# Two-layer GNN kernel in hand-synchronised Bass: the turn of the graph product back into node rows and the layout that the following normalisation reads

A Trainium2 kernel in raw Bass, reviewed for correctness before it was run.

## The reference

~~~python
import numpy as np
import jax
import jax.numpy as jnp
def _softmax(x, axis=-1):
    return jax.nn.softmax(x, axis=axis)
def _gelu(x):
    return jax.nn.gelu(x, approximate=True)
def _silu(x):
    return jax.nn.silu(x)
def _sigmoid(x):
    return jax.nn.sigmoid(x)
def _layernorm(x, axis=-1, eps=1e-05):
    m = jnp.mean(x, axis=axis, keepdims=True)
    v = jnp.var(x, axis=axis, keepdims=True)
    return (x - m) / jnp.sqrt(v + eps)
def _scatter_add(tgt, idx, src, axis=0):
    return tgt.at[idx].add(src)
def _segment_sum(src, seg, n):
    return jax.ops.segment_sum(src, seg, n)
kernel_name = 'mk_adj_preln_d2_adj_r2_941539'
def setup_inputs(seed: int=0):
    np.random.seed(seed)
    _w = jnp.asarray
    def _rec_inputs():
        import jax
        import jax.numpy as jnp
        _gk = jax.random.key(seed)
        x = 0.0001732 + 1 * jax.random.normal(jax.random.fold_in(_gk, 1), (5120, 64), jnp.float32)
        _w = (1.0 + jnp.arange(5120, dtype=jnp.float32)) ** (-0.5)
        _w = _w / _w.mean()
        _pij = jnp.clip(0.00078125 * _w[:, None] * _w[None, :], 0.0, 1.0)
        _a = jax.random.uniform(jax.random.fold_in(_gk, 2), (5120, 5120)) < _pij
        _af = _a.astype(jnp.float32)
        _af = _af * jax.random.uniform(jax.random.fold_in(_gk, 3), (5120, 5120), jnp.float32, 0.05, 0.02)
        adj = _af
        return (x, adj)
    x, adj = _rec_inputs()
    def _L0_gnn_setup():
        import jax, jax.numpy as jnp
        import numpy as np
        N_USERS = 2048
        N_ITEMS = 3072
        EMB = 64
        LN_EPS = 1e-05
        key = jax.random.key(seed)
        ks = jax.random.split(key, 10)
        N = N_USERS + N_ITEMS
        ego = jax.random.normal(ks[0], (N, EMB), jnp.float32)
        adj = (jax.random.uniform(ks[1], (N, N), jnp.float32) < 0.01).astype(jnp.float32) * 0.02
        xav = float(np.sqrt(6.0 / (EMB + EMB)))
        W_u = jax.random.uniform(ks[2], (EMB, EMB), jnp.float32, -xav, xav)
        W_i = jax.random.uniform(ks[3], (EMB, EMB), jnp.float32, -xav, xav)
        diag_u = jax.random.uniform(ks[4], (N_USERS,), jnp.float32, 0.99, 1.01)
        diag_i = jax.random.uniform(ks[5], (N_ITEMS,), jnp.float32, 0.99, 1.01)
        par_u = jax.random.uniform(ks[6], (2,), jnp.float32, 0.0, 0.99)
        par_i = jax.random.uniform(ks[7], (2,), jnp.float32, 0.0, 0.99)
        ln_gamma = jnp.ones((EMB,), jnp.float32)
        ln_beta = jnp.zeros((EMB,), jnp.float32)
        return {'ego_embeddings': ego, 'adj': adj, 'W_u': W_u, 'diag_u': diag_u, 'par_u': par_u, 'W_i': W_i, 'diag_i': diag_i, 'par_i': par_i, 'ln_gamma': ln_gamma, 'ln_beta': ln_beta}
    _L0_gnn_all = _L0_gnn_setup()
    _L0_gnn_in = {k: v for k, v in _L0_gnn_all.items() if k in ('W_u', 'diag_u', 'par_u', 'W_i', 'diag_i', 'par_i', 'ln_gamma', 'ln_beta')}
    del _L0_gnn_all
    def _L1_gnn_setup():
        import jax, jax.numpy as jnp
        import numpy as np
        N, D = (6144, 64)
        def _ggc(x, adj, W, wih, whh, bih, bhh):
            m = adj @ (x @ W)
            gi = m @ wih.T + bih
            gh = x @ whh.T + bhh
            i_r, i_z, i_n = jnp.split(gi, 3, axis=-1)
            h_r, h_z, h_n = jnp.split(gh, 3, axis=-1)
            r = jax.nn.sigmoid(i_r + h_r)
            z = jax.nn.sigmoid(i_z + h_z)
            n = jnp.tanh(i_n + r * h_n)
            return (1.0 - z) * n + z * x
        key = jax.random.key(seed)
        ks = jax.random.split(key, 8)
        s = 1.0 / np.sqrt(D)
        return {'x': jax.random.normal(ks[0], (N, D), jnp.float32), 'adj': jax.random.uniform(ks[1], (N, N), jnp.float32), 'W1': jax.random.normal(ks[2], (D, D), jnp.float32) * s, 'wih1': jax.random.normal(ks[3], (3 * D, D), jnp.float32) * s, 'whh1': jax.random.normal(ks[4], (3 * D, D), jnp.float32) * s, 'bih1': jnp.zeros((3 * D,), jnp.float32), 'bhh1': jnp.zeros((3 * D,), jnp.float32), 'W2': jax.random.normal(ks[5], (D, D), jnp.float32) * s, 'wih2': jax.random.normal(ks[6], (3 * D, D), jnp.float32) * s, 'whh2': jax.random.normal(ks[7], (3 * D, D), jnp.float32) * s, 'bih2': jnp.zeros((3 * D,), jnp.float32), 'bhh2': jnp.zeros((3 * D,), jnp.float32)}
    _L1_gnn_all = _L1_gnn_setup()
    _L1_gnn_in = {k: v for k, v in _L1_gnn_all.items() if k in ('W1', 'wih1', 'whh1', 'bih1', 'bhh1', 'W2', 'wih2', 'whh2', 'bih2', 'bhh2')}
    del _L1_gnn_all
    return {'x': x, 'adj': adj, 'L0_gnn_W_u': _L0_gnn_in['W_u'], 'L0_gnn_diag_u': _L0_gnn_in['diag_u'], 'L0_gnn_par_u': _L0_gnn_in['par_u'], 'L0_gnn_W_i': _L0_gnn_in['W_i'], 'L0_gnn_diag_i': _L0_gnn_in['diag_i'], 'L0_gnn_par_i': _L0_gnn_in['par_i'], 'L0_gnn_ln_gamma': _L0_gnn_in['ln_gamma'], 'L0_gnn_ln_beta': _L0_gnn_in['ln_beta'], 'L1_gnn_W1': _L1_gnn_in['W1'], 'L1_gnn_wih1': _L1_gnn_in['wih1'], 'L1_gnn_whh1': _L1_gnn_in['whh1'], 'L1_gnn_bih1': _L1_gnn_in['bih1'], 'L1_gnn_bhh1': _L1_gnn_in['bhh1'], 'L1_gnn_W2': _L1_gnn_in['W2'], 'L1_gnn_wih2': _L1_gnn_in['wih2'], 'L1_gnn_whh2': _L1_gnn_in['whh2'], 'L1_gnn_bih2': _L1_gnn_in['bih2'], 'L1_gnn_bhh2': _L1_gnn_in['bhh2']}
def reference(x, adj, L0_gnn_W_u, L0_gnn_diag_u, L0_gnn_par_u, L0_gnn_W_i, L0_gnn_diag_i, L0_gnn_par_i, L0_gnn_ln_gamma, L0_gnn_ln_beta, L1_gnn_W1, L1_gnn_wih1, L1_gnn_whh1, L1_gnn_bih1, L1_gnn_bhh1, L1_gnn_W2, L1_gnn_wih2, L1_gnn_whh2, L1_gnn_bih2, L1_gnn_bhh2):
    import jax
    import jax.numpy as jnp
    def _L0_gnn_ref(ego_embeddings, adj, W_u, diag_u, par_u, W_i, diag_i, par_i, ln_gamma, ln_beta):
        import jax, jax.numpy as jnp
        import numpy as np
        N_USERS = 2048
        N_ITEMS = 3072
        EMB = 64
        LN_EPS = 1e-05
        nu = diag_u.shape[0]
        res = ego_embeddings
        ego_u = ego_embeddings[:nu]
        ego_i = ego_embeddings[nu:]
        u = par_u[0] * par_u[1] * (diag_u[:, None] * ego_u @ W_u) + ego_u
        i = par_i[0] * par_i[1] * (diag_i[:, None] * ego_i @ W_i) + ego_i
        e = jnp.concatenate([u, i], axis=0)
        h = adj @ (adj.T @ e)
        mu = jnp.mean(h, axis=-1, keepdims=True)
        var = jnp.var(h, axis=-1, keepdims=True)
        out = (h - mu) * jax.lax.rsqrt(var + LN_EPS) * ln_gamma + ln_beta + res
        return out
    def _L1_gnn_ref(x, adj, W1, wih1, whh1, bih1, bhh1, W2, wih2, whh2, bih2, bhh2):
        import jax, jax.numpy as jnp
        import numpy as np
        N, D = (6144, 64)
        def _ggc(x, adj, W, wih, whh, bih, bhh):
            m = adj @ (x @ W)
            gi = m @ wih.T + bih
            gh = x @ whh.T + bhh
            i_r, i_z, i_n = jnp.split(gi, 3, axis=-1)
            h_r, h_z, h_n = jnp.split(gh, 3, axis=-1)
            r = jax.nn.sigmoid(i_r + h_r)
            z = jax.nn.sigmoid(i_z + h_z)
            n = jnp.tanh(i_n + r * h_n)
            return (1.0 - z) * n + z * x
        h = jax.nn.relu(_ggc(x, adj, W1, wih1, whh1, bih1, bhh1))
        return jax.nn.relu(_ggc(h, adj, W2, wih2, whh2, bih2, bhh2))
    h = jnp.maximum(_layernorm(x, axis=-1), 0.0)
    x = x + _L0_gnn_ref(h, adj, L0_gnn_W_u, L0_gnn_diag_u, L0_gnn_par_u, L0_gnn_W_i, L0_gnn_diag_i, L0_gnn_par_i, L0_gnn_ln_gamma, L0_gnn_ln_beta)
    h = jnp.maximum(_layernorm(x, axis=-1), 0.0)
    x = x + _L1_gnn_ref(h, adj, L1_gnn_W1, L1_gnn_wih1, L1_gnn_whh1, L1_gnn_bih1, L1_gnn_bhh1, L1_gnn_W2, L1_gnn_wih2, L1_gnn_whh2, L1_gnn_bih2, L1_gnn_bhh2)
    return x
_drawn_inputs = setup_inputs
def setup_inputs(seed=0):
    import zlib
    import numpy as np
    out = dict(_drawn_inputs(seed))
    spreads = {'L0_gnn_ln_gamma': (1.0, 0.2),
     'L0_gnn_ln_beta': (0.0, 0.1),
     'L1_gnn_bih1': (0.0, 0.8),
     'L1_gnn_bhh1': (0.0, 0.8),
     'L1_gnn_bih2': (0.0, 0.433),
     'L1_gnn_bhh2': (0.0, 0.8)}
    factors = {'L0_gnn_diag_u': 8.0,
     'L0_gnn_W_i': 3.029,
     'L0_gnn_diag_i': 8.0,
     'L1_gnn_W1': 4.684,
     'L1_gnn_wih1': 4.384,
     'L1_gnn_W2': 3.708,
     'L1_gnn_wih2': 3.712}
    for name, (base, spread) in spreads.items():
        noise = np.random.default_rng([zlib.crc32(name.encode()), seed]).standard_normal(out[name].shape)
        drawn = base * np.exp(spread * noise) if base else spread * noise
        out[name] = jnp.asarray(drawn.astype(out[name].dtype))
    for name, factor in factors.items():
        out[name] = (out[name] * factor).astype(out[name].dtype)
    return out
~~~

## The kernel before

This version failed with a data race:

~~~text
PsumBankConflict: PSUM bank conflict (core 0): PE WRITE(ps) and the earlier PE WRITE(ps) both use PSUM bank 6, partitions 0-31, and nothing orders them: the earlier instruction is PE instruction #3733 and engine PE is only synchronized with PE instructions through #3729. PSUM collision: two Tensor Engine matmuls from different row tiles (stationary operands at SBUF partitions 0 and 64, tiling mode 64x128) write the same PSUM bank quadrant (partitions 0-127 and 0-127) without ordering. The PE array runs different row tiles of one tiling mode concurrently; on trn2 this is NRT error 1004 (PSUM_COLLISION) at 4 or more fp32 columns per matmul and silently wrong sums at 1-2 columns. Order the two with a semaphore wait, or put them on different banks. (neuron-cc's scheduler fences such pairs, in a pass concourse does not run; Tile serializes the accesses to each PSUM bank.)
Prior Instruction I-3445 :  PE Matmult out=[dt.float32@ps_set+3264:[[4096, 128], [1, 64]]] in=[dt.float32@ident_set:[[128, 64], [1, 64]], dt.float32@es_set+384:[[2560, 64], [1, 128]]] start_tensor_calc=True stop_tensor_calc=True tile_size=(64, 128) tile_position=(0, 0) 
Current Instruction I-3446 :  PE Matmult out=[dt.float32@ps_set+3328:[[4096, 128], [1, 64]]] in=[dt.float32@ident_set+8256:[[128, 64], [1, 64]], dt.float32@es_set+163840:[[2560, 64], [1, 128]]] start_tensor_calc=True stop_tensor_calc=True tile_size=(64, 128) tile_position=(64, 0) 
Prior Instruction Traceback:
  File 
~~~

~~~python
from contextlib import ExitStack
import concourse.bass as bass
from concourse import mybir
F32 = mybir.dt.float32
ALU = mybir.AluOpType
ACT = mybir.ActivationFunctionType
AX = mybir.AxisListType
P = 128
D = 64
N = 5120
G = N // P
CACHED = 4
BLK = 512
GB = BLK // P
NR = N // BLK
NK = (N - CACHED * P) // BLK
LN_EPS = 1e-5
USER_GROUPS = 16
PAIRS = 5
NSTAGE = 4
NTURN = 3
def plan_sweeps():
    steps, chunks = [], []
    for t in range(2 * NR):
        R = t % NR
        if t < NR:
            ks = [k for k in range(NK) if k != R - 1]
            items = ks + ["cached"] + ([R - 1] if R > 0 else [])
        else:
            items = list(range(R, NK)) + ["cached"]
        gates_at = 0
        rows_at = max(0, min(4, len(items) - 2))
        for i, item in enumerate(items):
            if item == "cached":
                steps.append(("cached", t, R))
            else:
                steps.append(("chunk", len(chunks), t, R, item, i == 0))
                chunks.append((R, item))
            if t > 0 and i == gates_at:
                steps.append(("gates", t - 1))
            if t > 0 and i == rows_at:
                steps.append(("rows", t - 1))
                if 1 < t <= NR:
                    steps.append(("second", t - 1))
    steps += [("gates", 2 * NR - 1), ("rows", 2 * NR - 1)]
    return steps, chunks
def skewed(stages, counts):
    order = [(kind, stage, i - lag) for i in range(PAIRS + max(s[2] for s in stages))
             for kind, stage, lag in stages if 0 <= i - lag < PAIRS]
    at = {}
    for engine, (start, per) in counts.items():
        n = start
        for step in order:
            if step[:2] in per:
                n += per[step[:2]]
                at[(engine,) + step] = n
        at[engine] = n
    return order, at
DVE_SETUP = 7
PE_SETUP = 2
SETUP, setup_at = skewed(
    [("norm", "a", 0), ("norm", "b", 1), ("norm", "c", 2), ("turn", "", 2), ("keep", "", 2), ("prod", "", 3),
     ("e", "", 3)],
    {"dve": (DVE_SETUP, {("norm", "a"): 3, ("norm", "b"): 1, ("norm", "c"): 2, ("e", ""): 2}),
     "act": (0, {("norm", "a"): 1, ("norm", "b"): 1, ("norm", "c"): 1, ("keep", ""): 1}),
     "pe": (PE_SETUP, {("turn", ""): 1, ("prod", ""): 1})})
MIDDLE, mid_at = skewed(
    [("hrows", "", 0), ("norm1", "a", 0), ("norm1", "b", 1), ("norm1", "c", 2), ("norm2", "a", 3), ("norm2", "b", 4),
     ("norm2", "c", 5), ("turn", "", 5), ("keep", "", 5), ("y", "", 6), ("keep_y", "", 6)],
    {"dve": (0, {("norm1", "a"): 3, ("norm1", "b"): 1, ("norm1", "c"): 4, ("norm2", "a"): 3, ("norm2", "b"): 1,
                 ("norm2", "c"): 2, ("keep_y", ""): 1}),
     "act": (PAIRS, {("norm1", "a"): 1, ("norm1", "b"): 1, ("norm2", "a"): 1, ("norm2", "b"): 1,
                     ("norm2", "c"): 1, ("keep", ""): 4}),
     "pe": (0, {("hrows", ""): 1, ("turn", ""): 1, ("y", ""): 1})})
class Count:
    def __init__(self, sem):
        self.sem, self.n = sem, 0
    def up(self, instruction, by=1):
        self.n += by
        instruction.then_inc(self.sem, by)
        return self.n
def bass_two_layer_gnn(nc, x, adj, W_u, diag_u, par_u, W_i, diag_i, par_i, gamma, beta,
                       W1, wih1, whh1, bih1, bhh1, W2, wih2, whh2, bih2, bhh2, out):
    steps, chunks = plan_sweeps()
    POOL_X = 3 * PAIRS
    with ExitStack() as ctx:
        def sb(name, shape):
            return ctx.enter_context(nc.sbuf_tensor(name, shape, F32))
        def sem(name):
            return ctx.enter_context(nc.semaphore(name))
        at = sb("at", [P, CACHED, N])
        arena = sb("arena", [P, 14336])
        xs = sb("xs", [P, G, D])
        es = sb("es", [P, G, D])
        y1 = sb("y1", [P, G, D])
        hs = sb("hs", [P, N])
        work = sb("work", [P, 5, BLK])
        outs = sb("outs", [P, 2, GB * D])
        ident = sb("ident", [P, P])
        twice = sb("twice", [P, D])
        w_ui = sb("w_ui", [D, 2, D])
        w_rz = sb("w_rz", [P, 2, P])
        w_n = sb("w_n", [P, 2, P])
        w_12 = sb("w_12", [P, 2, D])
        gam = sb("gam", [P, D])
        bet = sb("bet", [P, D])
        b_ih = sb("b_ih", [P, 2, 2])
        b_hh = sb("b_hh", [P, 2, 2])
        b_rz = sb("b_rz", [P, 2])
        par = sb("par", [P, 2, 2])
        parp = sb("parp", [P, 2])
        dT = sb("dT", [G, P])
        coef = sb("coef", [P, G])
        eps = sb("eps", [P, 1])
        stat = sb("stat", [P, PAIRS, 4, 8])
        zT = sb("zT", [P, P])
        zs = sb("zs", [P, 2, D])
        nat = arena[:, 0:2 * G * P].rearrange("p (s g c) -> p s g c", s=2, g=G)
        incoming = arena[:, 0:NSTAGE * 2048].rearrange("p (s f) -> p s f", s=NSTAGE)
        turned = arena[:, NSTAGE * 2048:(NSTAGE + NTURN) * 2048].rearrange("p (s j i) -> p s j i", s=NTURN, j=GB)
        raw = y1[:, 32:40, :].rearrange("p (w h) d -> p w h d", w=4)
        h0T = y1[:, 0:32, :].rearrange("p (s g) d -> p s (g d)", s=2)
        hT = es[:].rearrange("p g d -> p (g d)")
        y2 = es
        scratch = [hs[:, :].rearrange("p (s f) -> p s f", s=10),
                   arena[:, NSTAGE * 2048:NSTAGE * 2048 + 5120].rearrange("p (s f) -> p s f", s=10)]
        ps = ctx.enter_context(nc.psum_tensor("ps", [P, 8, BLK], F32))
        Z_BANK, TP_BANK = 5, 6
        s_x = sem("x_loaded")
        s_w = sem("weights_loaded")
        s_idg = sem("identity_on_pool")
        s_id = sem("identity_ready")
        s_dve = sem("dve_steps")
        s_dve2 = sem("dve_mid_steps")
        s_act = sem("act_steps")
        s_act2 = sem("act_mid_steps")
        s_pe = sem("pe_setup_steps")
        s_pe2 = sem("pe_mid_steps")
        s_pool = sem("pool_steps")
        s_nat = [sem(f"block_loaded_{i}") for i in range(2)]
        s_tp = sem("transposes_done")
        s_ta = sem("transposes_kept_by_act")
        s_tv = sem("transposes_kept_by_dve")
        s_zT = sem("z_transposed_done")
        s_zc = sem("z_transposed_copied")
        s_zn = sem("z_rows_done")
        s_z = sem("z_ready")
        s_p2 = sem("block_product_done")
        s_stage = [sem(f"chunk_loaded_{i}") for i in range(NSTAGE)]
        s_turn = sem("chunk_transposed")
        s_used = sem("chunk_used")
        s_m1 = sem("product_done")
        s_mt = sem("upper_half_moved")
        s_m = sem("product_kept")
        s_g = sem("gates_done")
        s_rz = sem("sigmoid_done")
        s_u = sem("tanh_input_ready")
        s_n = sem("tanh_done")
        s_hv = sem("new_state_ready")
        s_h = sem("new_state_kept")
        s_r = sem("rows_done")
        s_y = sem("rows_kept")
        s_m2t = sem("second_upper_half_moved")
        s_m2k = sem("second_product_kept")
        s_gd = sem("gate_steps")
        s_out = [sem(f"stored_{i}") for i in range(2)]
        weight_loads = [
            (dT[0:USER_GROUPS, :], diag_u.rearrange("(g p) -> g p", p=P)),
            (dT[USER_GROUPS:G, :], diag_i.rearrange("(g p) -> g p", p=P)),
            (par[:, 0, :], par_u.partition_broadcast(P)),
            (par[:, 1, :], par_i.partition_broadcast(P)),
            (w_ui[:, 0, :], W_u), (w_ui[:, 1, :], W_i),
            (gam[:], gamma.partition_broadcast(P)), (bet[:], beta.partition_broadcast(P)),
            (w_12[D:P, 0, :], W1), (w_12[D:P, 1, :], W2),
        ]
        for w, m in enumerate((wih1, whh1, wih2, whh2)):
            weight_loads += [(raw[:, w, 0, :], m[0:P, :]), (raw[0:D, w, 1, :], m[P:3 * D, :])]
        for l, (bi, bh) in enumerate(((bih1, bhh1), (bih2, bhh2))):
            weight_loads += [
                (b_ih[:, l, 0:1], bi[0:P].rearrange("(p o) -> p o", o=1)),
                (b_hh[:, l, 0:1], bh[0:P].rearrange("(p o) -> p o", o=1)),
                (b_ih[D:P, l, 1:2], bi[P:3 * D].rearrange("(p o) -> p o", o=1)),
                (b_hh[0:D, l, 1:2], bh[P:3 * D].rearrange("(p o) -> p o", o=1)),
            ]
        WEIGHTS_IN = 16 * len(weight_loads)
        def pair(buf, c):
            return buf[:].rearrange("p (h g) d -> p h g d", h=2)[:, :, 4 * c:4 * c + 4, :]
        def eight(ap):
            return ap.rearrange("p (h g d) -> p h g d", h=2, g=4)
        def spread(col):
            return col.rearrange("p (h g o) -> p h g o", h=2, o=1).broadcast_to([P, 2, 4, D])
        def spread3(col):
            return col.rearrange("p (g o) -> p g o", o=1).broadcast_to([P, 8, D])
        def rows_of(row):
            return row.rearrange("p (g d) -> p g d", g=1).broadcast_to([P, 8, D])
        def group_of(c, i):
            return 4 * c + i if i < 4 else 20 + 4 * c + i - 4
        def in_group_order(R, natural):
            if R * GB >= G - CACHED:
                return natural.rearrange("p (q j b) -> p q j b", q=4, b=32)
            return natural.rearrange("p (j q b) -> p q j b", q=4, b=32)
        def quarters(ap):
            return ap.rearrange("p (q j b) -> p q j b", q=4, b=32)
        last_of = {s[2 if s[0] == "chunk" else 1]: s for s in steps if s[0] in ("chunk", "cached")}
        block = ctx.enter_context(nc.Block())
        @block.sync
        def _(sp):
            sp.dma_start(xs[:], x.rearrange("(g p) d -> p g d", p=P)).then_inc(s_x, 16)
            def load_block(col, slot):
                sp.dma_start(nat[:, slot], adj[:, bass.ds(col, P)].rearrange("(g p) c -> p g c", p=P)
                             ).then_inc(s_nat[slot], 16)
            load_block(0, 0)
            load_block(P, 1)
            with sp.Fori(1, G // 2) as pr:
                for i in range(2):
                    sp.wait_ge(s_zT, pr * 2 + (i - 1))
                    load_block(pr * (2 * P) + i * P, i)
            sp.wait_ge(s_zT, G)
            for n, (R, k) in enumerate(chunks):
                slot = n % NSTAGE
                if n >= NSTAGE:
                    sp.wait_ge(s_turn, n - NSTAGE + 1)
                rows = adj[R * BLK:(R + 1) * BLK, :].rearrange("(i a) c -> a i c", a=32)
                for q in range(4):
                    sp.dma_start(incoming[32 * q:32 * q + 32, slot].rearrange("p (i c) -> p i c", c=P),
                                 rows[:, :, k * BLK + q * P:k * BLK + (q + 1) * P]).then_inc(s_stage[slot], 16)
        @block.gpsimd
        def _(pool):
            own = Count(s_idg)
            n = own.up(nc.gpsimd.memset(ident[:], 0.0))
            pool.wait_ge(s_idg, n)
            nc.gpsimd.affine_select(out=ident[:], in_=ident[:], compare_op=ALU.not_equal, fill=1.0, base=0,
                                    pattern=[[-1, P]], channel_multiplier=1).then_inc(s_id, 1)
            pool.wait_ge(s_w, WEIGHTS_IN)
            done = Count(s_pool)
            for c in range(PAIRS):
                pool.wait_ge(s_act, setup_at["act", "norm", "c", c])
                xv = pair(xs, c)
                n = done.up(nc.gpsimd.tensor_tensor(xv, xv, eight(scratch[0][:, 5 + c, :]), ALU.add))
                pool.wait_ge(s_pool, n)
                for h in range(2):
                    v = xs[:, 20 * h + 4 * c:20 * h + 4 * c + 4, :]
                    done.up(nc.gpsimd.tensor_tensor(
                        v, v, bet[:].rearrange("p (g d) -> p g d", g=1).broadcast_to([P, 4, D]), ALU.add))
        @block.scalar
        def _(act):
            for dst, src in weight_loads:
                act.dma_start(dst, src).then_inc(s_w, 16)
            def norm_step(stage, c, centred, s_d, s_a, sc):
                act.wait_ge(s_d, centred)
                if stage == "a":
                    nc.scalar.activation(sc[:, 5 + c, :], sc[:, c, :], ACT.Square).then_inc(s_a, 1)
                elif stage == "b":
                    nc.scalar.activation(stat[:, c, 2, :], stat[:, c, 1, :], ACT.Sqrt, bias=eps[:], scale=1.0 / D
                                         ).then_inc(s_a, 1)
                else:
                    nc.scalar.activation(sc[:, 5 + c, :], sc[:, c, :], ACT.Relu).then_inc(s_a, 1)
            for kind, stage, c in SETUP:
                if kind == "norm":
                    norm_step(stage, c, setup_at["dve", "norm", stage, c], s_dve, s_act, scratch[0])
                elif kind == "keep":
                    act.wait_ge(s_pe, setup_at["pe", "turn", "", c])
                    if c >= 2:
                        act.wait_ge(s_pe, setup_at["pe", "prod", "", c - 2])
                    nc.scalar.activation(h0T[0:D, c % 2, :].rearrange("p (b f) -> p b f", b=2),
                                         ps[0:D, 2 * (c % 2):2 * (c % 2) + 2, :], ACT.Copy).then_inc(s_act, 1)
            def keep_z(b, half):
                act.wait_ge(s_zn, b + 1)
                nc.scalar.activation(zs[:, half, :], ps[:, TP_BANK + 1, 0:D], ACT.Copy).then_inc(s_z, 1)
            def keep_transposes(b, slot, first, z_of=None):
                for s in range(0, 10, 2):
                    act.wait_ge(s_tp, b * 10 + (s + 1))
                    if s == 0 and not first:
                        act.wait_ge(s_p2, b - 1)
                    nc.scalar.activation(at[:, slot, s * BLK:(s + 1) * BLK], ps[:, TP_BANK, :], ACT.Copy
                                         ).then_inc(s_ta, 1)
                    if s == 0 and z_of:
                        keep_z(*z_of)
            keep_transposes(0, 0, True)
            keep_transposes(1, 1, True, (0, 0))
            with act.Fori(2, G - CACHED, 2) as b:
                for i in range(2):
                    keep_transposes(b + i, i, False, (b + (i - 1), 1 - i))
            for b in range(G - CACHED, G):
                keep_transposes(b, b - (G - CACHED), False, (b - 1, (b - 1) % 2))
            keep_z(G - 1, (G - 1) % 2)
            act.wait_ge(s_p2, G)
            for c in range(PAIRS):
                nc.scalar.activation(hT[:, c * BLK:(c + 1) * BLK], ps[:, c, :], ACT.Copy).then_inc(s_act2, 1)
            for kind, stage, c in MIDDLE:
                if kind == "norm2" or (kind == "norm1" and stage != "c"):
                    norm_step(stage, c, mid_at["dve", kind, stage, c], s_dve2, s_act2, scratch[1])
                elif kind == "keep":
                    act.wait_ge(s_pe2, mid_at["pe", "turn", "", c])
                    for h in range(2):
                        nc.scalar.activation(hs[D:P, (h * 20 + 4 * c) * P:(h * 20 + 4 * c + 4) * P],
                                             ps[D:P, 4 + h, :], ACT.Copy).then_inc(s_act2, 1)
                        nc.scalar.activation(in_group_order(c + 5 * h, work[D:P, 2 * (c % 2) + h, :]),
                                             quarters(ps[D:P, 4 + h, :]), ACT.Copy).then_inc(s_act2, 1)
            for step in steps:
                if step[0] == "gates":
                    t = step[1]
                    l, R = t // NR, t % NR
                    cols = slice(R * BLK, (R + 1) * BLK)
                    act.wait_ge(s_m1, t + 1)
                    if t > 0:
                        act.wait_ge(s_m, t)
                    nc.scalar.activation(work[0:D, 0, :], ps[D:P, t % 2, :], ACT.Copy).then_inc(s_mt, 1)
                    act.wait_ge(s_g, t + 1)
                    if t > 0:
                        act.wait_ge(s_hv, t)
                    nc.scalar.activation(work[:, 1, :], ps[:, 4, :], ACT.Sigmoid, bias=b_rz[:, l:l + 1]
                                         ).then_inc(s_rz, 1)
                    act.wait_ge(s_u, t + 1)
                    nc.scalar.activation(work[D:P, 3, :], work[D:P, 2, :], ACT.Tanh, bias=b_ih[D:P, l, 1:2]
                                         ).then_inc(s_n, 1)
                    act.wait_ge(s_hv, t + 1)
                    if t < NR:
                        nc.scalar.activation(hs[D:P, cols], work[D:P, 2, :], ACT.Relu)
                        nc.scalar.activation(in_group_order(R, work[D:P, 0, :]), quarters(work[D:P, 2, :]), ACT.Relu
                                             ).then_inc(s_h, 1)
                    else:
                        nc.scalar.activation(hs[D:P, cols], work[D:P, 2, :], ACT.Relu).then_inc(s_h, 1)
                elif step[0] == "rows":
                    t = step[1]
                    R = t % NR
                    act.wait_ge(s_r, t + 1)
                    if t < NR:
                        nc.scalar.activation(y2[:, GB * R:GB * R + GB, :].rearrange("p g d -> p (g d)"),
                                             ps[:, 6, 0:GB * D], ACT.Copy).then_inc(s_y, 1)
                    else:
                        act.wait_ge(s_y, t + 1)
                        act.dma_start(out[R * BLK:(R + 1) * BLK, :].rearrange("(g p) d -> p g d", p=P),
                                      outs[:, R % 2, :].rearrange("p (g d) -> p g d", d=D)
                                      ).then_inc(s_out[R % 2], 16)
                elif step[0] == "second":
                    R = step[1]
                    act.wait_ge(s_used, last_of[R][1] + 1)
                    if R > 1:
                        act.wait_ge(s_m2k, R - 1)
                    nc.scalar.activation(work[0:D, 4, :], ps[D:P, 2 + R % 2, :], ACT.Copy).then_inc(s_m2t, 1)
            for i in range(2):
                act.wait_ge(s_out[i], 16 * (NR // 2))
        @block.vector
        def _(dve):
            own = Count(s_dve)
            own.up(nc.vector.memset(eps[:], LN_EPS))
            n = own.up(nc.vector.memset(w_n[:], 0.0))
            dve.wait_ge(s_w, WEIGHTS_IN)
            own.up(nc.vector.tensor_tensor(parp[:], par[:, :, 0], par[:, :, 1], ALU.mult))
            own.up(nc.vector.tensor_tensor(b_rz[:], b_ih[:, :, 0], b_hh[:, :, 0], ALU.add))
            dve.wait_ge(s_id, 1)
            n = own.up(nc.vector.tensor_tensor(twice[:], ident[:, 0:D], ident[:, D:P], ALU.add))
            dve.wait_ge(s_pe, 2)
            dve.wait_ge(s_dve, n)
            last = None
            for (g0, g1, w) in ((0, USER_GROUPS, 0), (USER_GROUPS, G, 1)):
                last = nc.vector.tensor_scalar(coef[:, g0:g1], ps[:, 7, g0:g1], parp[:, w:w + 1], None, ALU.mult)
            own.up(last)
            for l in range(2):
                nc.vector.tensor_copy(w_rz[:, l, :], ps[:, 4 + l, 0:P])
                nc.vector.tensor_copy(w_n[0:D, l, D:P], ps[0:D, 4 + l, P + D:2 * P])
                last = nc.vector.tensor_copy(w_n[D:P, l, 0:D], ps[D:P, 4 + l, P:P + D])
            own.up(last)
            assert own.n == DVE_SETUP
            def norm_step(cnt, stg, c, src, s_a, a_done, sc):
                st = stat[:, c]
                if stg == "a":
                    n = cnt.up(nc.vector.tensor_reduce(st[:, 0, :], src, AX.X, ALU.add))
                    dve.wait_ge(cnt.sem, n)
                    n = cnt.up(nc.vector.tensor_scalar(st[:, 0, :], st[:, 0, :], -1.0 / D, None, ALU.mult))
                    dve.wait_ge(cnt.sem, n)
                    if len(src.shape) == 4:
                        cnt.up(nc.vector.tensor_tensor(eight(sc[:, c, :]), src, spread(st[:, 0, :]), ALU.add))
                    else:
                        cnt.up(nc.vector.tensor_tensor(sc[:, c, :].rearrange("p (g d) -> p g d", d=D), src,
                                                       spread3(st[:, 0, :]), ALU.add))
                elif stg == "b":
                    dve.wait_ge(s_a, a_done)
                    cnt.up(nc.vector.tensor_reduce(st[:, 1, :], sc[:, 5 + c, :].rearrange("p (g d) -> p g d", d=D),
                                                   AX.X, ALU.add))
                else:
                    dve.wait_ge(s_a, a_done)
                    n = cnt.up(nc.vector.reciprocal(st[:, 3, :], st[:, 2, :]))
                    dve.wait_ge(cnt.sem, n)
                    v = sc[:, c, :].rearrange("p (g d) -> p g d", d=D)
                    cnt.up(nc.vector.tensor_tensor(v, v, spread3(st[:, 3, :]), ALU.mult))
            dve.wait_ge(s_x, 16)
            for kind, stage, c in SETUP:
                if kind == "norm":
                    before = {"a": None, "b": "a", "c": "b"}[stage]
                    norm_step(own, stage, c, pair(xs, c), s_act,
                              before and setup_at["act", "norm", before, c], scratch[0])
                elif kind == "e":
                    dve.wait_ge(s_pe, setup_at["pe", "prod", "", c])
                    for h in range(2):
                        g0 = 20 * h + 4 * c
                        last = nc.vector.tensor_tensor(
                            es[:, g0:g0 + 4, :],
                            ps[:, 4, h * 4 * D:(h + 1) * 4 * D].rearrange("p (g d) -> p g d", d=D),
                            coef[:, g0:g0 + 4].rearrange("p (g o) -> p g o", o=1).broadcast_to([P, 4, D]), ALU.mult)
                    n = own.up(last)
                    dve.wait_ge(s_dve, n)
                    own.up(nc.vector.tensor_tensor(pair(es, c), pair(es, c), eight(scratch[0][:, 5 + c, :]), ALU.add))
            assert own.n == setup_at["dve"]
            def keep_transposes(b, slot, first):
                for s in range(1, 10, 2):
                    dve.wait_ge(s_tp, b * 10 + (s + 1))
                    if s == 1 and not first:
                        dve.wait_ge(s_p2, b - 1)
                    nc.vector.tensor_copy(at[:, slot, s * BLK:(s + 1) * BLK], ps[:, TP_BANK + 1, :]
                                          ).then_inc(s_tv, 1)
            def keep_zT(b):
                dve.wait_ge(s_zT, b + 1)
                nc.vector.tensor_copy(zT[:], ps[:, Z_BANK, 0:P]).then_inc(s_zc, 1)
            keep_transposes(0, 0, True)
            keep_zT(0)
            keep_transposes(1, 1, True)
            with dve.Fori(2, G - CACHED, 2) as b:
                for i in range(2):
                    keep_zT(b + (i - 1))
                    keep_transposes(b + i, i, False)
            for b in range(G - CACHED, G):
                keep_zT(b - 1)
                keep_transposes(b, b - (G - CACHED), False)
            keep_zT(G - 1)
            mid = Count(s_dve2)
            sc = scratch[1]
            for kind, stage, c in MIDDLE:
                if kind in ("norm1", "norm2"):
                    if stage == "a":
                        if kind == "norm1":
                            dve.wait_ge(s_pe2, mid_at["pe", "hrows", "", c])
                            src = ps[:, 6 + c % 2, :].rearrange("p (g d) -> p g d", d=D)
                        else:
                            dve.wait_ge(s_dve2, mid_at["dve", "norm1", "c", c])
                            src = pair(xs, c)
                        norm_step(mid, "a", c, src, None, None, sc)
                    else:
                        norm_step(mid, stage, c, None, s_act2,
                                  mid_at["act", kind, "a" if stage == "b" else "b", c], sc)
                    if kind == "norm1" and stage == "c":
                        dve.wait_ge(s_dve2, mid.n)
                        v = sc[:, c, :].rearrange("p (g d) -> p g d", d=D)
                        n = mid.up(nc.vector.tensor_tensor(v, v, rows_of(gam[:]), ALU.mult))
                        dve.wait_ge(s_dve2, n)
                        dve.wait_ge(s_pool, POOL_X)
                        mid.up(nc.vector.tensor_tensor(pair(xs, c), eight(sc[:, c, :]), pair(xs, c), ALU.add))
                elif kind == "keep_y":
                    dve.wait_ge(s_pe2, mid_at["pe", "y", "", c])
                    mid.up(nc.vector.tensor_copy(pair(y1, c), eight(ps[:, 3, :])))
            assert mid.n == mid_at["dve"]
            def turn_chunk(n):
                slot, to = n % NSTAGE, n % NTURN
                dve.wait_ge(s_stage[slot], 64 * (n // NSTAGE + 1))
                if n >= NTURN:
                    dve.wait_ge(s_used, n - NTURN + 1)
                nc.vector.transpose(turned[:, to].rearrange("p j (i a) -> p i j a", a=32),
                                    incoming[:, slot].rearrange("p (i j b) -> p i j b", j=GB, b=32)
                                    ).then_inc(s_turn, 1)
            g = Count(s_gd)
            dve.wait_ge(s_pe2, mid_at["pe", "turn", "", PAIRS - 1])
            turn_chunk(0)
            turn_chunk(1)
            for step in steps:
                if step[0] == "chunk":
                    if step[1] + 2 < len(chunks):
                        turn_chunk(step[1] + 2)
                elif step[0] == "gates":
                    t = step[1]
                    l, R = t // NR, t % NR
                    cols = slice(R * BLK, (R + 1) * BLK)
                    dve.wait_ge(s_mt, t + 1)
                    if t > NR:
                        n = g.up(nc.vector.tensor_tensor(work[0:D, 0, :], work[0:D, 0, :], hs[0:D, cols], ALU.add))
                        dve.wait_ge(s_gd, n)
                    nc.vector.tensor_tensor(hs[0:D, cols], ps[0:D, t % 2, :], work[0:D, 0, :], ALU.add
                                            ).then_inc(s_m, 1)
                    dve.wait_ge(s_rz, t + 1)
                    n = g.up(nc.vector.scalar_tensor_tensor(out=work[D:P, 2, :], in0=ps[0:D, 5, :],
                                                            scalar=b_hh[0:D, l, 1:2], in1=work[0:D, 1, :],
                                                            op0=ALU.add, op1=ALU.mult))
                    dve.wait_ge(s_gd, n)
                    nc.vector.tensor_tensor(work[D:P, 2, :], ps[D:P, 5, :], work[D:P, 2, :], ALU.add
                                            ).then_inc(s_u, 1)
                    dve.wait_ge(s_n, t + 1)
                    n = g.up(nc.vector.tensor_tensor(work[D:P, 2, :], hs[D:P, cols], work[D:P, 3, :], ALU.subtract))
                    dve.wait_ge(s_gd, n)
                    n = g.up(nc.vector.tensor_tensor(work[D:P, 2, :], work[D:P, 2, :], work[D:P, 1, :], ALU.mult))
                    dve.wait_ge(s_gd, n)
                    nc.vector.tensor_tensor(work[D:P, 2, :], work[D:P, 2, :], work[D:P, 3, :], ALU.add
                                            ).then_inc(s_hv, 1)
                elif step[0] == "rows" and step[1] >= NR:
                    t = step[1]
                    R = t % NR
                    dve.wait_ge(s_r, t + 1)
                    if R >= 2:
                        dve.wait_ge(s_out[R % 2], 16 * (R // 2))
                    nc.vector.tensor_tensor(outs[:, R % 2, :], ps[:, 6, 0:GB * D],
                                            xs[:, GB * R:GB * R + GB, :].rearrange("p g d -> p (g d)"), ALU.add
                                            ).then_inc(s_y, 1)
                elif step[0] == "second":
                    R = step[1]
                    dve.wait_ge(s_m2t, R)
                    nc.vector.tensor_tensor(hs[0:D, R * BLK:(R + 1) * BLK], ps[0:D, 2 + R % 2, :], work[0:D, 4, :],
                                            ALU.add).then_inc(s_m2k, 1)
        @block.tensor
        def _(pe):
            mm = nc.tensor.matmul
            pe.wait_ge(s_w, WEIGHTS_IN)
            pe.wait_ge(s_id, 1)
            mm(ps[:, 7, 0:G], dT[:, :], ident[0:G, 0:G], start=True, stop=True).then_inc(s_pe, 1)
            for l in range(2):
                ih, hh = raw[:, 2 * l], raw[:, 2 * l + 1]
                mm(ps[0:D, 4 + l, 0:P], ih[:, 0, :], ident[:, :], start=True, stop=True)
                mm(ps[D:P, 4 + l, 0:P], hh[:, 0, :], ident[:, :], start=True, stop=True)
                mm(ps[0:D, 4 + l, P + D:2 * P], ih[0:D, 1, :], ident[0:D, 0:D], start=True, stop=True)
                last = mm(ps[D:P, 4 + l, P:P + D], hh[0:D, 1, :], ident[0:D, 0:D], start=True, stop=True)
            last.then_inc(s_pe, 1)
            for kind, _, c in SETUP:
                if kind == "turn":
                    pe.wait_ge(s_act, setup_at["act", "norm", "c", c])
                    if c >= 2:
                        pe.wait_ge(s_act, setup_at["act", "keep", "", c - 2])
                    for i in range(8):
                        last = mm(ps[0:D, 2 * (c % 2) + i // 4, (i % 4) * P:(i % 4 + 1) * P],
                                  scratch[0][:, 5 + c, i * D:(i + 1) * D], ident[:, :], start=True, stop=True)
                    last.then_inc(s_pe, 1)
                elif kind == "prod":
                    pe.wait_ge(s_act, setup_at["act", "keep", "", c])
                    pe.wait_ge(s_dve, setup_at["dve", "e", "", c - 1] if c else DVE_SETUP)
                    for i in range(8):
                        last = mm(ps[:, 4, i * D:(i + 1) * D], h0T[0:D, c % 2, i * P:(i + 1) * P],
                                  w_ui[:, 0 if group_of(c, i) < USER_GROUPS else 1, :], start=True, stop=True)
                    last.then_inc(s_pe, 1)
            def h_products(b, slot, half, first, last_block, which):
                done = None
                for m in which:
                    h, bank = m % 2, m // 2
                    done = mm(ps[D * h:D * h + D, bank, :], zs[:, half, :],
                              at[:, slot, (h * 5 + bank) * BLK:(h * 5 + bank + 1) * BLK],
                              start=first, stop=last_block, skip_group_check=True)
                return done
            def z_rows(b):
                pe.wait_ge(s_zc, b + 1)
                mm(ps[:, TP_BANK + 1, 0:D], zT[:], twice[:], start=True, stop=True, skip_group_check=True
                   ).then_inc(s_zn, 1)
            def iteration(b, slot, buf, nat_wait, prev):
                for s in range(10):
                    if s == 0:
                        pe.wait_ge(s_nat[buf], nat_wait)
                    if s % 2 == 0:
                        pe.wait_ge(s_ta, b * 5 + s // 2)
                    else:
                        pe.wait_ge(s_tv, b * 5 + s // 2)
                        if s == 1:
                            pe.wait_ge(s_z, b)
                    for i in range(4):
                        last = nc.tensor.transpose(ps[:, TP_BANK + s % 2, i * P:(i + 1) * P],
                                                   nat[:, buf, 4 * s + i, :], ident[:])
                    last.then_inc(s_tp, 1)
                    if s == 0:
                        pe.wait_ge(s_tv, b * 5)
                        z_rows(b - 1)
                    for i in range(4):
                        g = 4 * s + i
                        last = mm(ps[D * (g % 2):D * (g % 2) + D, Z_BANK, 0:P], es[:, g, :], nat[:, buf, g, :],
                                  start=g < 2, stop=g >= G - 2, skip_group_check=True)
                    if s == 9:
                        last.then_inc(s_zT, 1)
                    if s % 2 == 1:
                        done = h_products(b - 1, prev[0], prev[1], prev[2], False, (s - 1, s))
                        if s == 9:
                            done.then_inc(s_p2, 1)
            pe.wait_ge(s_dve, setup_at["dve"])
            for s in range(10):
                if s == 0:
                    pe.wait_ge(s_nat[0], 16)
                if s >= 2:
                    if s % 2 == 0:
                        pe.wait_ge(s_ta, s // 2)
                    else:
                        pe.wait_ge(s_tv, s // 2)
                for i in range(4):
                    last = nc.tensor.transpose(ps[:, TP_BANK + s % 2, i * P:(i + 1) * P], nat[:, 0, 4 * s + i, :],
                                               ident[:])
                last.then_inc(s_tp, 1)
                for i in range(4):
                    g = 4 * s + i
                    last = mm(ps[D * (g % 2):D * (g % 2) + D, Z_BANK, 0:P], es[:, g, :], nat[:, 0, g, :],
                              start=g < 2, stop=g >= G - 2, skip_group_check=True)
            last.then_inc(s_zT, 1)
            iteration(1, 1, 1, 16, prev=(0, 0, True))
            with pe.Fori(2, G - CACHED, 2) as b:
                for i in range(2):
                    iteration(b + i, i, i, b * 8 + 16, prev=(1 - i, 1 - i, False))
            for b in range(G - CACHED, G):
                slot = b - (G - CACHED)
                iteration(b, slot, b % 2, 16 * (b // 2 + 1), prev=(1 if slot == 0 else slot - 1, (b - 1) % 2, False))
            pe.wait_ge(s_ta, 5 * G)
            pe.wait_ge(s_tv, 5 * G)
            z_rows(G - 1)
            pe.wait_ge(s_z, G)
            h_products(G - 1, CACHED - 1, (G - 1) % 2, False, True, range(10)).then_inc(s_p2, 1)
            for kind, _, c in MIDDLE:
                if kind == "hrows":
                    pe.wait_ge(s_act2, c + 1)
                    if c >= 2:
                        pe.wait_ge(s_dve2, mid_at["dve", "norm1", "a", c - 2])
                    for i in range(8):
                        h = i // 4
                        last = mm(ps[:, 6 + c % 2, i * D:(i + 1) * D],
                                  hT[D * h:D * h + D, c * BLK + (i % 4) * P:c * BLK + (i % 4 + 1) * P],
                                  ident[D * h:D * h + D, D * h:D * h + D], start=True, stop=True)
                    last.then_inc(s_pe2, 1)
                elif kind == "turn":
                    pe.wait_ge(s_act2, mid_at["act", "norm2", "c", c])
                    if c >= 1:
                        pe.wait_ge(s_act2, mid_at["act", "keep", "", c - 1])
                    else:
                        pe.wait_ge(s_act2, PAIRS)
                    for i in range(8):
                        last = mm(ps[D:P, 4 + i // 4, (i % 4) * P:(i % 4 + 1) * P],
                                  scratch[1][:, 5 + c, i * D:(i + 1) * D], ident[:, :], start=True, stop=True)
                    last.then_inc(s_pe2, 1)
                elif kind == "y":
                    pe.wait_ge(s_act2, mid_at["act", "keep", "", c])
                    if c >= 1:
                        pe.wait_ge(s_dve2, mid_at["dve", "keep_y", "", c - 1])
                    for i in range(8):
                        last = mm(ps[:, 3, i * D:(i + 1) * D], work[D:P, 2 * (c % 2) + i // 4, (i % 4) * P:(i % 4 + 1) * P], w_12[D:P, 0, :],
                                  start=True, stop=True)
                    last.then_inc(s_pe2, 1)
            for step in steps:
                if step[0] in ("chunk", "cached"):
                    if step[0] == "chunk":
                        _, n, t, R, k, start = step
                        pe.wait_ge(s_turn, n + 1)
                    else:
                        _, t, R = step
                        k, start = NK, t == 2 * NR - 1
                    if t == 0:
                        pe.wait_ge(s_dve2, mid_at["dve", "keep_y", "", k % PAIRS])
                    elif t >= NR:
                        pe.wait_ge(s_y, min(k, NR - 1) + 1)
                    if start and t >= 2:
                        pe.wait_ge(s_m, t - 1)
                    ys = y1 if t < NR else y2
                    second = t < NR and k < R and step[0] == "chunk"
                    if second:
                        pe.wait_ge(s_y, k + 1)
                        if k == 0 and R >= 3:
                            pe.wait_ge(s_m2k, R - 2)
                    ends = last_of[t] == step
                    for j in range(GB):
                        moving = (turned[:, n % NTURN, j, :] if step[0] == "chunk"
                                  else at[:, j, R * BLK:(R + 1) * BLK])
                        h = j % 2
                        last = mm(ps[D * h:D * h + D, t % 2, :], ys[:, GB * k + j, :], moving,
                                  start=start and j < 2, stop=ends and j >= 2, skip_group_check=True)
                    if ends:
                        last.then_inc(s_m1, 1)
                    if second:
                        for j in range(GB):
                            h = j % 2
                            last = mm(ps[D * h:D * h + D, 2 + R % 2, :], y2[:, GB * k + j, :],
                                      turned[:, n % NTURN, j, :], start=k == 0 and j < 2,
                                      stop=k == R - 1 and j >= 2, skip_group_check=True)
                    if step[0] == "chunk":
                        last.then_inc(s_used, 1)
                elif step[0] == "gates":
                    t = step[1]
                    l, R = t // NR, t % NR
                    pe.wait_ge(s_m, t + 1)
                    if t >= 1:
                        pe.wait_ge(s_u, t)
                    mm(ps[:, 4, :], w_rz[:, l, :], hs[:, R * BLK:(R + 1) * BLK], start=True, stop=True)
                    mm(ps[:, 5, :], w_n[:, l, :], hs[:, R * BLK:(R + 1) * BLK], start=True, stop=True
                       ).then_inc(s_g, 1)
                elif step[0] == "rows":
                    t = step[1]
                    R = t % NR
                    pe.wait_ge(s_h, t + 1)
                    if t >= 1:
                        pe.wait_ge(s_y, t)
                    for j in range(GB):
                        if t < NR:
                            last = mm(ps[:, 6, j * D:(j + 1) * D], work[D:P, 0, j * P:(j + 1) * P], w_12[D:P, 1, :],
                                      start=True, stop=True)
                        else:
                            last = mm(ps[:, 6, j * D:(j + 1) * D], hs[D:P, R * BLK + j * P:R * BLK + (j + 1) * P],
                                      ident[D:P, D:P], start=True, stop=True)
                    last.then_inc(s_r, 1)
_INS = ["x", "adj", "L0_gnn_W_u", "L0_gnn_diag_u", "L0_gnn_par_u", "L0_gnn_W_i", "L0_gnn_diag_i", "L0_gnn_par_i",
        "L0_gnn_ln_gamma", "L0_gnn_ln_beta", "L1_gnn_W1", "L1_gnn_wih1", "L1_gnn_whh1", "L1_gnn_bih1", "L1_gnn_bhh1",
        "L1_gnn_W2", "L1_gnn_wih2", "L1_gnn_whh2", "L1_gnn_bih2", "L1_gnn_bhh2"]
_OUTS = [((5120, 64), "float32")]
def kernel(**inputs):
    import numpy as _np
    import concourse.bacc as _bacc
    from concourse import mybir as _mybir
    from concourse.bass_utils import run_bass_kernel_spmd as _run
    nc = _bacc.Bacc("TRN2", target_bir_lowering=False, num_devices=1)
    arrays, args = {}, []
    for name in _INS:
        a = _np.ascontiguousarray(inputs[name])
        arrays[f"in_{name}_dram"] = a
        args.append(nc.dram_tensor(f"in_{name}_dram", a.shape, _mybir.dt.from_np(a.dtype), kind="ExternalInput").ap())
    for i, (shape, dtype) in enumerate(_OUTS):
        dt = _mybir.dt.from_np(_np.dtype(dtype))
        args.append(nc.dram_tensor(f"out_{i}_dram", shape, dt, kind="ExternalOutput").ap())
    bass_two_layer_gnn(nc, *args)
    r = _run(nc, [arrays], core_ids=[0])
    return r.results[0]["out_0_dram"]
~~~

## The change

After the first graph product, the transposed result sits in SBUF with node blocks 0–4 on partitions 0–63 and blocks 5–9 on partitions 64–127. The change turns both halves back to node rows with one full 128x128 identity matmul per column group, in place of two 64-row matmuls that land in one PSUM bank. Each bank then holds its rows as (group, half, feature), and the normalisation reads it through a rearranged four-dimensional view that restores (half, group, feature). All semaphore counts are meant to stay as they were.

~~~diff
--- before.py
+++ after.py
@@ -430,9 +430,9 @@
                 if kind in ("norm1", "norm2"):
                     if stage == "a":
                         if kind == "norm1":
                             dve.wait_ge(s_pe2, mid_at["pe", "hrows", "", c])
-                            src = ps[:, 6 + c % 2, :].rearrange("p (g d) -> p g d", d=D)
+                            src = ps[:, 6 + c % 2, :].rearrange("p (g h d) -> p h g d", h=2, d=D)
                         else:
                             dve.wait_ge(s_dve2, mid_at["dve", "norm1", "c", c])
                             src = pair(xs, c)
                         norm_step(mid, "a", c, src, None, None, sc)
@@ -606,13 +606,11 @@
                 if kind == "hrows":
                     pe.wait_ge(s_act2, c + 1)
                     if c >= 2:
                         pe.wait_ge(s_dve2, mid_at["dve", "norm1", "a", c - 2])
-                    for i in range(8):
-                        h = i // 4
-                        last = mm(ps[:, 6 + c % 2, i * D:(i + 1) * D],
-                                  hT[D * h:D * h + D, c * BLK + (i % 4) * P:c * BLK + (i % 4 + 1) * P],
-                                  ident[D * h:D * h + D, D * h:D * h + D], start=True, stop=True)
+                    for i in range(GB):
+                        last = mm(ps[:, 6 + c % 2, i * P:(i + 1) * P], hT[:, c * BLK + i * P:c * BLK + (i + 1) * P],
+                                  ident[:, :], start=True, stop=True)
                     last.then_inc(s_pe2, 1)
                 elif kind == "turn":
                     pe.wait_ge(s_act2, mid_at["act", "norm2", "c", c])
                     if c >= 1:
~~~

## The check

The check is the build for the chip, then a run in the instruction-level simulator with its race detector on. The run must end, and the outputs must be finite and agree with the reference within bounds. The ways it can end:

A. it passes
B. a data race: two accesses to the same memory (SBUF, PSUM or DRAM) that nothing orders, a PSUM bank conflict among them
C. a semaphore race: a wait that different increments can meet, or an increment or clear that is not ordered with a wait and can change what the wait sees
D. deadlock or hang: instructions wait on each other for ever, whether the build finds the cycle, the simulator stops, or the run times out
E. NaN or inf turns up in an output or on the way
F. wrong values: finite, but they differ from the reference by more than the check allows
G. a read of memory that was never written or still holds another tile's data, or an access out of bounds
H. the build refuses the kernel: no space, an operand or instruction that the hardware rules do not allow, or a check of the builder such as low-precision accumulation
I. the chip stops the program with an error

## The review, before the run

**Changed matmuls.** `hT[:, c * BLK + i * P:...]` against `ident[:, :]` has K=128 and M=128, so no row tiles remain in `hrows`. The reported collision came from stationary operands at partitions 0 and 64, and that pair is gone. Four outputs of 128 columns fill the 512-column bank exactly.

**Layout.** out[p, q] = hT[q, c·512+i·128+p]. Columns 0–63 are group 4c+i and columns 64–127 are group 20+4c+i, because `h_products` puts block h·5+bank on half h. The bank is therefore (g h d), and `"p (g h d) -> p h g d"` gives [128,2,4,64]. That takes the 4-D branch of `norm_step`, whose `eight(sc)` and `spread(st)` are in (h, g) order. `pair(xs, c)` uses the same order. The view has three free dimensions that do not merge (steps 64, 128, 1). The `turned` transpose already uses such a pattern on VectorE.

**Counts.** `hrows` still increments `s_pe2` once per c, and norm1 "a" still makes three `s_dve2` steps. The `mid_at` table therefore holds.

**Banks 6 and 7.** Before the first write PE has waited for `s_ta` and `s_tv` at 5·G and for `s_z` at G. Reuse for c≥2 waits for norm1 "a" of c-2, which comes after both VectorE reads. `hT` block c is ordered by `s_act2 >= c + 1`, and that one activation writes all 128 partitions.

The earlier run stopped at the first such pair, so everything behind it deserves tracing.

- **Other row tiles.** `y` and `rows` use only partitions 64–127 (`work[D:P...]`, `hs[D:P...]`). Setup's `prod` uses only 0–63, in bank 4. No bank gets both tiles unordered. Chunk products are K=128 in two column tiles.
- **Banks 4 and 5.** `turn` c waits for keep c-1. Gates t waits for `s_u >= t`, which also implies the sigmoid read. For gates 0, `y` 4 had waited for keep 4.
- **Bank 3.** `y` c waits for `keep_y` c-1. The partial for R=1 comes after sweep 0, which waited for `keep_y` 4.
- **Banks 0 and 1.** The start at t≥2 waits for `s_m >= t-1`, that is gates t-2. ScalarE's read precedes it through `s_mt`.
- **Banks 2 and 3 in the early second layer.** k=0 is always first and k=R-1 always last. R≥3 waits for `s_m2k >= R-2`.
- **`work`.** keep c reuses slots that `y` c-2 read, and `turn` c follows `y` c-2 in PE order. `work[D:P, 0]` is rewritten in gates t+1, after ScalarE waited for `s_r` of rows t.
- **Arena.** `incoming` covers 0–8191, while scratch[1] and `turned` begin at 8192. `turn_chunk(0)` waits for PE's last `turn`. SP waits for `s_zT >= G` before overwriting `nat`.
- **Chunk ring.** There are 135 chunks. Turn n+2 waits for `s_used >= n`, the load of chunk n waits for `s_turn >= n-3`, and each load adds 4·16=64. No cycle is found.
- **`s_y`.** ScalarE makes increments 1–10 and VectorE the rest. VectorE's first follows `s_r >= 11`, which PE raised after waiting for `s_y >= 10`, so the two sources are ordered.
- **`hs`.** The second-layer partial overwrites m of block R only after VectorE waited for `s_rz`, past the gate matmuls.

**Indices.** The 32x32 transposes put node q·128+32j+b on partition 32q+b of group j, and `in_group_order` permutes y to match. Block 9 stays natural for the cached columns. Items `range(R, NK)` plus cached complete the k<R partials.

**Numerics and uninitialised reads.** Everything is fp32, identity products add only zeros, and zero-degree rows meet eps under the root. The unwritten halves of `w_12`, `b_ih` and `raw` are never read.

The least trusted place is the untested main sweep, where `rows`, `second` and `gates` interleave over `work` and PSUM banks 0–6. The new three-dimensional PSUM view comes next.

Chances: A 77%, B 8%, C 2%, D 2%, E 1%, F 6%, G 1%, H 2%, I 1%.

Forecast: A

## The result

The version passed the check.

## Why

**The collision is removed at its source.** In the earlier run the prior write goes to `ps_set+3264`. That is 6·512+192, so bank 6, columns 192–255. Its stationary operand, the slice of `hT` on partitions 0–63, starts at `es_set+384`, which makes it c=0, i=3.

The next write goes to `ps_set+3328`, which is i=4, read from `es_set+163840` (64·2560, partition 64). Two row tiles therefore followed each other into one bank with nothing between them.

The new matmul takes `hT[:, c * BLK + i * P:c * BLK + (i + 1) * P]` against `ident[:, :]`, with K=128 and M=128. It occupies the whole array, so no second row tile exists. Four outputs of 128 columns fill the 512-column bank once. Splitting the contraction by halves again, with both halves in one bank and no wait, would bring the conflict back.

**The layout follows the matmul.** Output i puts group 4c+i in columns 0–63 and group 20+4c+i in columns 64–127. The bank is then (g, h, d), and `"p (g h d) -> p h g d"` hands on (h, g, d).

`norm_step` sees four dimensions and takes the branch with `eight(sc[:, c, :])` and `spread(st[:, 0, :])`. The later residual add uses `pair(xs, c)` in the same order.

With the old three-dimensional view, slot 1 at c=0 would hold group 20 and be added to `xs` group 1. Both views are eight groups of 64, so the result would be finite and wrong. That variant was not run.

**The counts did not move.** Eight matmuls became four, but only `last.then_inc(s_pe2, 1)` counts, so each c still gives one step. Norm1 "a" still makes three `s_dve2` steps, and the third is its last PSUM read. PE waits for exactly that one before reusing bank 6 or 7 at c≥2. Had the count stopped at the reduction, the subtraction would have raced with the next fill.

**`hT` is whole when read.** One ScalarE copy writes all 128 partitions of column block c, and `pe.wait_ge(s_act2, c + 1)` covers it. `y2` shares that memory, but its first write waits for `s_r`, which PE raises after all of `hrows`.

**Bank 6 passes from `hrows` to `rows`.** The guard `if t >= 1` gives rows 0 no `s_y` wait. The order comes from the chain before it. PE's `y` 4 waited for keep 4. Keep 4 waited for `turn` 4, which waited for norm2 "c" of c=4, which lies behind VectorE's norm1 of c=4.

**What lies behind.** PE reached `hrows` in the earlier run only after setup and the whole first product, so the race detector had already let those through. The middle phase, the sweeps and the comparison with the reference are first decided by this pass.

The evidence does not settle how near the values lie to the bounds. It also shows no run with only one half of the change.

## On a chip

The pass leaves open how ScalarE's table results for `Sqrt`, `Sigmoid` and `Tanh` compare with the reference on silicon. Neither version was run on a chip, so the status 1004 named in the tool message for the earlier one is not confirmed here either.

## The review in hindsight

The forecast was right, and two steps decided it. "K=128 and M=128, so no row tiles remain in `hrows`" closes the reported fault. The (g h d) working, tied to the 4-D branch of `norm_step`, closes the way in which the repair could have spoilt values.

Going on to list other K=64 products by row tile was also sound, because the first run had stopped at its first conflict. The list leaves out setup's four K=64 weight products, which all sit on partitions 0–63 and had already run.

One gap is real, and one precedent could have been stronger. The paragraph on banks 6 and 7 stops at c≥2 and never shows what orders bank 6 between `hrows` of c=4 and rows 0, where the `if t >= 1` guard skips the wait. The chain through `y` 4 does order it, but the review did not say so.

For the view it cited the `turned` transpose as precedent, an instruction that had passed the build but that VectorE issues only after PE's last `turn`, behind the point where the first run stopped. The `pair(xs, c)` reduction in setup has the same [128, 2, 4, 64] shape, though its last two dimensions are contiguous, and it had already run.

## What to carry to other kernels

When several matmuls fill one PSUM bank, list the stationary operands' start partitions: two row tiles of one tiling mode that write the same PSUM bank quadrant need a wait or an explicit drain between them, or different banks, while one full-height matmul avoids the question. If a repair changes which columns a matmul fills, follow the new order through every reader, since a view with the right element count but the wrong order can give finite, wrong numbers. After a run that stopped at its first conflict, check all the code behind that point as if it had never been run.
